# A change to a kernel

A Trainium2 kernel in Tile. Each change is traced through the code before it is run; then its result is given, and at the end why.

## The inputs

From the reference program:

~~~python
kernel_name = 'mk_gnn_ffn_d4_gnn_r32_202eb6'
~~~

The reference program's inputs, by name, type and shape:

~~~text
x: float32 [3125, 256]
src: int32 [50000]
dst: int32 [50000]
L0_gnn_W: float32 [256, 256]
L0_gnn_att_src: float32 [4, 64]
L0_gnn_att_dst: float32 [4, 64]
L0_gnn_bias: float32 [256]
L0_ffn_router_w: float32 [8, 256]
L0_ffn_w1: float32 [8, 256, 256]
L0_ffn_b1: float32 [8, 256]
L0_ffn_w2: float32 [8, 256, 256]
L0_ffn_b2: float32 [8, 256]
L1_gnn_W1: float32 [256, 256]
L1_gnn_a1_src: float32 [4, 64]
L1_gnn_a1_dst: float32 [4, 64]
L1_gnn_W2: float32 [256, 256]
L1_gnn_a2_src: float32 [1, 256]
L1_gnn_a2_dst: float32 [1, 256]
L1_ffn_U_i: float32 [256, 256]
L1_ffn_V_i: float32 [256, 256]
L1_ffn_b_i: float32 [256]
L1_ffn_U_f: float32 [256, 256]
L1_ffn_V_f: float32 [256, 256]
L1_ffn_b_f: float32 [256]
L1_ffn_U_c: float32 [256, 256]
L1_ffn_V_c: float32 [256, 256]
L1_ffn_b_c: float32 [256]
L1_ffn_U_o: float32 [256, 256]
L1_ffn_V_o: float32 [256, 256]
L1_ffn_b_o: float32 [256]
L2_gnn_W1: float32 [256, 256]
L2_gnn_b1: float32 [256]
L2_gnn_W2: float32 [256, 256]
L2_gnn_b2: float32 [256]
L2_gnn_W3: float32 [256, 256]
L2_gnn_b3: float32 [256]
L2_ffn_Wr: float32 [256, 8]
L2_ffn_br: float32 [8]
L2_ffn_ln_g: float32 [8, 256]
L2_ffn_ln_b: float32 [8, 256]
L2_ffn_W1: float32 [8, 256, 1024]
L2_ffn_b1: float32 [8, 1024]
L2_ffn_W2: float32 [8, 1024, 256]
L2_ffn_b2: float32 [8, 256]
L3_gnn_W: float32 [256, 256]
L3_ffn_Wg: float32 [256, 8]
L3_ffn_bg: float32 [8]
L3_ffn_W1: float32 [8, 256, 512]
L3_ffn_b1: float32 [8, 512]
L3_ffn_W2: float32 [8, 512, 256]
L3_ffn_b2: float32 [8, 256]
~~~

## The kernel

This version passes the check below. Parts that the changes do not touch are left out, as marked.

~~~python
from contextlib import ExitStack
import concourse.bass as bass
import concourse.tile as tile
from concourse import mybir
from concourse.ap import dram_disjoint_views
from concourse._compat import with_exitstack
from concourse.masks import make_identity
F32 = mybir.dt.float32
I32 = mybir.dt.int32
BF16 = mybir.dt.bfloat16
FP16 = mybir.dt.float16
AF = mybir.ActivationFunctionType
ALU = mybir.AluOpType
AX = mybir.AxisListType
PSUM = bass.MemoryType.PSUM
DRAM = bass.MemoryType.DRAM
P = 128
N = 3125
NT = 25
NP = NT * P
LAST = N - (NT - 1) * P
D = 256
KD = D // P
NH, HC = 4, 64
E = 8
EP, ET = 125, 400
DUMP = NP * NP
GRP = 5
# ... lines 29 to 35 stand in the diff
PE_ONLY, SP_ONLY = (mybir.EngineType.PE,), (mybir.EngineType.SP,)
GROUPS, CHUNK = 2, 49
ROUNDS = 5
SKIP = 20
TOL = 2.0**-16
# ... lines 41 to 43 left out
def spans(width):
    return [(t, min(width, NT - t)) for t in range(0, NT, width)]
def even_spans(width):
    count = -(-NT // width)
    cuts = [-(-NT * i // count) for i in range(count + 1)]
    return [(a, b - a) for a, b in zip(cuts, cuts[1:])]
class Net:
    def __init__(self, ctx, tc, w, out):
        self.tc, self.nc, self.w, self.out = tc, tc.nc, w, out
        nc = tc.nc
        const = ctx.enter_context(tc.tile_pool(name="const", bufs=1))
        dram = ctx.enter_context(tc.tile_pool(name="dram", bufs=1, space=DRAM))
        self.x = const.tile([P, NT, D], F32, name="x")
        self.ident = const.tile([P, P], F32, name="ident")
        make_identity(nc, self.ident)
        self.ones = const.tile([P, P], F32, name="ones")
# ... lines 60 to 66 stand in the diff
        nc.vector.memset(self.real, 1.0)
        nc.vector.tensor_reduce(self.real[:, NT - 1 :], self.ident[:, 0:LAST], AX.X, ALU.add)
        self.slots = dram.tile([E * EACH, D + 1], F32, name="slots")
        self.results = dram.tile([2 * NP + SLOTS * P, D], F32, name="results")
        self.after = const.tile([P, P], F32, name="after")
        nc.gpsimd.affine_select(
# ... lines 73 to 78 stand in the diff
        self.ctm = self.ct[0:DUMP, :].rearrange("(t p d) o -> p t (d o)", p=P, d=NP)
    def pool(self, ctx, name, bufs, **kw):
        if "space" not in kw:
            kw["reuse_waits"] = "tile"
        return ctx.enter_context(self.tc.tile_pool(name=name, bufs=bufs, **kw))
    def load(self, pool, name, shape, rearrange=None, **kw):
        t = pool.tile(shape, F32, name=name)
        src = self.w[name]
        self.nc.sync.dma_start(t, src.rearrange(rearrange, **kw) if rearrange else src)
        return t
    def load_matrix(self, pool, name, cols):
        return self.load(pool, name, [P, KD, cols], "(k p) o -> p k o", p=P)
# ... lines 91 to 98 left out
        for t0 in range(0, NT - 1, 6):
# ... lines 100 to 104 left out
        whole = min(n, NT - 1 - t0)
# ... lines 106 to 113 left out
        nc, few = self.nc, 5
# ... lines 115 to 140 left out
        pt = psum.tile([P, KD, P], F32, name="tp", padded_shape=[P, 512 // P, P])
# ... lines 142 to 152 left out
    def product(self, ps, xt, wt):
        for k in range(KD):
            self.nc.tensor.matmul(ps, xt[:, k, :], wt[:, k, :], start=(k == 0), stop=(k == KD - 1))
    def edges_by_window(self, ctx, c, keep):
        nc = self.nc
        psum = self.pool(ctx, "tabps", 2, space=PSUM)
        dram = self.pool(ctx, "tabdram", 1, space=DRAM)
# ... lines 160 to 164 left out
        runs = dram.tile([RUNS, 2 * P], I32, name="runs")
# ... lines 166 to 168 left out
        def number(name, pattern, rows=P, to=None, channel=0):
            shape = [rows] + [size for step, size in pattern]
            t = c.tile(shape, F32, name=name)
            nc.gpsimd.iota(
                t, pattern=pattern, base=0, channel_multiplier=channel,
                allow_small_or_imprecise_dtypes=True,
            )
            if to is None:
                return t
            short = to.tile(shape, FP16, name=name + "s")
            nc.vector.tensor_copy(short, t)
# ... lines 180 to 185 stand in the diff
        self.ones16 = keep.tile([P, 1], BF16, name="ones16")
        nc.vector.memset(self.ones16, 1.0)
        pickf = c.tile([EP, ET // PICK], F32, name="pickf")
        nc.vector.tensor_copy(pickf, picks)
        three = [EP, 2 * HALF, ET // PICK]
        below = c.tile(three, F32, name="below")
        nc.vector.tensor_tensor(
            below, pickf.unsqueeze(1).to_broadcast(three),
            starts[:EP, :].unsqueeze(2).to_broadcast(three), op=ALU.is_lt,
# ... lines 195 to 223 stand in the diff
                    nc.gpsimd.indirect_dma_start(
                        out=raw[:, i, j * P : (j + 1) * P].rearrange("p e c -> p (e c)"),
# ... lines 226 to 233 stand in the diff
        part = c.tile(sides, I32, name="part")
        low = c.tile(sides, F32, name="low")
        nc.vector.tensor_scalar(part, raw[:, :, :, 0], P - 1, None, op0=ALU.bitwise_and)
        nc.vector.tensor_copy(low, part)
        high = c.tile(sides, F32, name="high")
        nc.vector.tensor_scalar(part, raw[:, :, :, 0], 7, None, op0=ALU.logical_shift_right)
        nc.vector.tensor_copy(high, part)
        rel = c.tile(sides, F32, name="rel")
        nc.vector.tensor_copy(rel, raw[:, :, :, 1])
        for i in range(2):
            nc.vector.tensor_scalar(
                rel[:, i], rel[:, i], base[:, i : i + 1], None, op0=ALU.subtract
            )
        inside = c.tile(sides, F32, name="inside")
        nc.vector.tensor_scalar(inside, rel, 0.0, None, op0=ALU.is_ge)
        nc.vector.scalar_tensor_tensor(
            inside, rel, float(WIN), inside, op0=ALU.is_lt, op1=ALU.mult
        )
        key = c.tile(sides, F32, name="key")
        nc.vector.scalar_tensor_tensor(key, high, float(WIN), rel, op0=ALU.mult, op1=ALU.add)
        for t in (key, rel):
            nc.vector.scalar_tensor_tensor(t, t, 1.0, inside, op0=ALU.add, op1=ALU.mult)
            nc.vector.tensor_scalar(t, t, -1.0, None, op0=ALU.add)
        turned = []
        for name, of in (("relt", rel), ("lowt", low), ("keyt", key)):
            to = keep.tile([P, 2 * HALF, TILES], FP16, name=name)
            for i in range(2):
                pt = psum.tile([P, 512], F32, name="tabp")
                for j in range(TILES):
                    nc.tensor.transpose(
                        pt[:, j * HALF : (j + 1) * HALF], of[:, i, j * P : (j + 1) * P],
                        self.ident[:HALF, :HALF],
                    )
                nc.scalar.copy(
                    to[:, i * HALF : (i + 1) * HALF, :],
                    pt[:, : TILES * HALF].rearrange("p (j w) -> p w j", w=HALF),
                )
            turned.append(to)
        self.relt, self.lowt, self.keyt = turned
    def count_degrees(self, ctx, c):
# ... lines 274 to 278 left out
        nc.vector.tensor_scalar(out, odd, 0.0, float(WIN), op0=ALU.is_ge, op1=ALU.mult)
        nc.vector.tensor_add(odd, odd, out)
        pd = one.tile([P, 512], F32, name="pd")
        quarter = HALF // 10
        four = [P, quarter, 2 * WIN, 2 * TILES]
        pairs = relt.rearrange("p (q two) j -> p q (two j)", two=2)
        def some(q0):
            hot = c.tile(four, BF16, name=f"same{q0 // quarter % 2}")
            nc.vector.tensor_tensor(
                hot, pairs[:, q0 : q0 + quarter].unsqueeze(2).to_broadcast(four),
                self.rows32.unsqueeze(1).to_broadcast(four), op=ALU.is_equal,
            )
            for q in range(q0, q0 + quarter):
                t, r = divmod(q, 4)
                for j in range(2 * TILES):
                    nc.tensor.matmul(
                        pd[r * 32 : (r + 1) * 32, t : t + 1], hot[:, q - q0, :, j], self.ones16,
                        start=(j == 0), stop=(j == 2 * TILES - 1), tile_position=(0, r * 32),
# ... lines 297 to 309 stand in the diff
        for t0, n in spans(4):
            pr = psum.tile([P, 512], F32, name="tp")
            for j in range(n):
                nc.tensor.transpose(
                    pr[:, j * P : (j + 1) * P],
                    col[:, t0 + j : t0 + j + 1].to_broadcast([P, P]), self.ident,
                )
            nc.scalar.copy(to[:, t0 * P : (t0 + n) * P], pr[:, : n * P])
    def table(self, keep):
        nc = self.nc
        with ExitStack() as ctx:
            others = self.count_degrees(ctx, keep)
            acc = self.pool(ctx, "tabacc", 4, space=PSUM)
            lows = self.pool(ctx, "tablow", 2)
            hot = self.pool(ctx, "tabhot", 3)
            out = self.pool(ctx, "tabout", 2)
            keys = NT * WIN
            few, two = 8, 2
# ... lines 328 to 330 left out
                cols = out.tile([P, NT, block * WIN], F32, name="cols")
# ... lines 332 to 382 left out
            before = c.tile([P, P], F32, name="before")
# ... lines 384 to 420 left out
                    first = wk.tile([EP, block], F32, name="first")
                    nc.vector.tensor_scalar(first, prior[:, b], 0.0, None, op0=ALU.is_equal)
                    rel = wk.tile([EP, block], F32, name="rel")
# ... lines 424 to 434 left out
    def degrees(self, ctx, c, wk, di):
        nc = self.nc
        psum = self.pool(ctx, "degpsum", 1, space=PSUM)
        iota = c.tile([P, P], F32, name="iota")
# ... lines 439 to 451 left out
        pd = psum.tile([P, 512], F32, name="pd")
        eight = 8
        for t0 in range(0, ET, eight):
            hot = []
            for part, size in zip(parts, (NT, P)):
                three = [EP, eight, size]
                to = wk.tile(three, BF16, name=f"hot{size}")
                nc.vector.tensor_tensor(
                    to, iota[:EP, :size].unsqueeze(1).to_broadcast(three),
                    part[:, t0 : t0 + eight].unsqueeze(2).to_broadcast(three), op=ALU.is_equal,
                )
                hot.append(to)
            for i in range(eight):
                nc.tensor.matmul(
                    pd[:, :NT], hot[1][:, i, :], hot[0][:, i, :],
# ... lines 467 to 486 stand in the diff
        nc.sync.dma_start(wt[:, :, :D], self.w[name].rearrange("(k p) o -> p k o", p=P))
        for i, a in enumerate(att):
            row = self.load_row(pool, a, D)
            prod = pool.tile([P, KD, nh, D // nh], F32, name=a + "prod")
            nc.vector.tensor_mul(
                prod.rearrange("p k h c -> p k (h c)"), wt[:, :, :D],
                row.unsqueeze(1).to_broadcast([P, KD, D]),
            )
            nc.vector.tensor_reduce(
                wt[:, :, D + i * nh : D + (i + 1) * nh], prod, AX.X, ALU.add
            )
        return wt
    def values(self, psum, xt, wt, hv, t):
        ph = psum.tile([P, 512], F32, name="tp")
        cols = wt.shape[-1]
# ... lines 502 to 509 left out
        pt = psum.tile([P, 512], F32, name="tp")
# ... lines 511 to 515 left out
        pm = psum.tile([P, 512], F32, name="tp")
# ... lines 517 to 524 left out
        source = pool.tile(three, F32, name=name + "source")
        nc.scalar.activation(source, u, AF.Exp, scale=-0.8)
# ... lines 527 to 530 left out
        for t0, n in spans(5):
# ... lines 532 to 539 left out
        wide, two = 4, min(nh, 2)
        cpool = self.pool(ctx, name + "c", 5)
# ... lines 542 to 546 left out
                pq = psum.tile([P, 512], F32, name="tp")
# ... lines 548 to 556 left out
        for i, (t0, n) in enumerate(chunks):
# ... lines 558 to 591 left out
        pc = psum.tile([P, 512], F32, name="tp")
        nc.tensor.matmul(pc[:1, :1], count, self.ones[:, 0:1], start=True, stop=True)
        nc.vector.tensor_copy(self.flags[:, flag : flag + 1], pc[:1, :1])
    def attend4(self, ctx, name, psum, hv, prepared, loops, need, flag, done, ready=None):
# ... lines 596 to 598 left out
        two = self.pool(ctx, name + "two", 2)
        accp = self.pool(ctx, name + "acc", 2, space=PSUM)
        small, source, target = prepared
        dens = one.tile([P, NT, nh], F32, name=name + "dens")
        if loops:
            own = one.tile([P, NT, nh], F32, name=name + "own")
# ... lines 605 to 624 left out
            raw = one.tile([P, 3, 512], F32, name="raw")
# ... lines 626 to 629 left out
                pd = psum.tile([P, 4, P], F32, name="tp")
# ... lines 631 to 641 left out
                pn = psum.tile([P, 512], F32, name="tp")
# ... lines 643 to 670 left out
        two = self.pool(ctx, name + "two", 2)
        accp = self.pool(ctx, name + "acc", 6, space=PSUM)
        small, source, target = self.prepare(one, psum, name, 1, hv)
# ... lines 674 to 676 left out
            return [accp.tile([P, 512], F32, name="acc") for j in range(n)]
# ... lines 678 to 721 left out
                    xn = pw.tile([P, D], F32, name="xn")
                    self.normed(xn, x, stats, t)
                    xts[t] = pw.tile([P, KD, P], F32, name="xt")
# ... lines 725 to 735 left out
            def done(t, num, inv):
                rows = wk.tile([P, NH, HC], F32, name="rows")
                for h in range(NH):
                    nc.scalar.mul(rows[:, h, :], num[:, h, :], inv[:, h : h + 1])
                r = rows.rearrange("p h c -> p (h c)")
                nc.vector.tensor_add(r, r, bias)
                grown = wk.tile([P, D], F32, name="grown")
                nc.scalar.activation(grown, r, AF.Exp)
                nc.scalar.activation(r, r, AF.Relu)
                nc.vector.tensor_add(x[:, t, :], x[:, t, :], r)
                nc.vector.scalar_tensor_tensor(
                    x[:, t, :], grown, 1.0, x[:, t, :], op0=ALU.min, op1=ALU.add
                )
# ... lines 749 to 778 left out
                        xn = pw.tile([P, D], F32, name="xn")
                        self.normed(xn, x, stats, t)
                        xts[t] = pw.tile([P, KD, P], F32, name="xt")
# ... lines 782 to 785 left out
                    rows = wk.tile([P, NH, HC], F32, name="rows")
# ... lines 787 to 797 left out
            def done(t, num, inv):
                nc.vector.scalar_tensor_tensor(
                    x[:, t, :], num, inv, x[:, t, :], op0=ALU.mult, op1=ALU.add
                )
# ... lines 802 to 806 left out
        ph = psum.tile([P, 512], F32, name="tp")
# ... lines 808 to 811 left out
        for a, to in ((att[0], a_src), (att[1], a_dst)):
# ... lines 813 to 822 left out
        wide = 3
        cw = wide * P
        cpool = self.pool(ctx, name + "c", 6)
        one = self.pool(ctx, name + "one", 1)
        two = self.pool(ctx, name + "two", 2)
        accp = self.pool(ctx, name + "acc", 1, space=PSUM)
        psum = self.pool(ctx, name + "ps", 3, space=PSUM)
        for t0, n in spans(wide):
# ... lines 831 to 848 left out
                pt = psum.tile([P, nh, P], F32, name="tp", padded_shape=[P, NH, P])
# ... lines 850 to 864 left out
                    pt = psum.tile([P, 512], F32, name="tp")
# ... lines 866 to 894 left out
            raw = one.tile([HC + 1, NH, cw], F32, name="raw")
# ... lines 896 to 898 left out
                pt = psum.tile([P, NH, HC + 1], F32, name="tp", padded_shape=[P, NH, P])
# ... lines 900 to 907 left out
                rows = two.tile([P, NH, HC], F32, name="rows")
# ... lines 909 to 932 left out
                    xn = pw.tile([P, D], F32, name="xn")
                    self.normed(xn, x, stats, t)
                    xt = pw.tile([P, KD, P], F32, name="xt")
# ... lines 936 to 938 left out
            def done(t, rows):
                r = rows.rearrange("p h c -> p (h c)")
                nc.vector.tensor_add(r, r, bias)
                neg = wk.tile([P, D], F32, name="neg")
                nc.vector.tensor_scalar(neg, r, 0.0, None, op0=ALU.min)
                nc.scalar.activation(neg, neg, AF.Exp)
                nc.vector.tensor_scalar(r, r, 0.0, -1.0, op0=ALU.max, op1=ALU.add)
                nc.vector.tensor_add(r, r, neg)
                nc.vector.tensor_add(x[:, t, :], x[:, t, :], r)
            self.attend(ctx, "gen_g0a", NH, True, hv, scores, done)
    def gnn1_general(self):
        nc, x = self.nc, self.x
        with ExitStack() as ctx:
# ... lines 952 to 956 left out
            with ExitStack() as first:
                c1 = self.pool(first, "gen_g1const1", 1)
                hv1, scores1 = self.layer_tiles(c1, "gen_g1a", NH)
                with ExitStack() as inner:
# ... lines 961 to 966 left out
                    for t in range(NT):
                        xn = pw.tile([P, D], F32, name="xn")
                        self.normed(xn, x, stats, t)
                        xt = pw.tile([P, KD, P], F32, name="xt")
                        self.transposed(psum, xt, xn)
                        self.project(pw, psum, xt, t, wt, att, NH, hv1, scores1)
                psum2 = self.pool(first, "gen_g1ps2", 1, space=PSUM)
                def between(t, rows):
                    r = rows.rearrange("p h c -> p (h c)")
                    nc.vector.tensor_scalar(r, r, 0.0, None, op0=ALU.max)
                    xt = wk.tile([P, KD, P], F32, name="ht")
                    self.transposed(psum2, xt, r)
                    self.project(wk, psum2, xt, t, wt2, att2, 1, hv2, scores2)
                self.attend(first, "gen_g1a", NH, False, hv1, scores1, between)
            def done(t, rows):
                nc.vector.tensor_add(
# ... lines 983 to 1039 stand in the diff
            disc = c.tile([P, NT], F32, name="disc")
            if loops:
                nc.gpsimd.tensor_tensor(disc, self.deg, self.expo, op=ALU.pow)
                dis = other.tile([P, NP], F32, name="dis")
            else:
                experts.open_weights(0)
                experts.open_weights(1)
                some = c.tile([P, NT], F32, name="some")
                nc.vector.tensor_scalar(some, self.deg, -1.0, 0.0, op0=ALU.add, op1=ALU.is_gt)
                nc.vector.tensor_scalar(disc, self.deg, -1.0, 1.0, op0=ALU.add, op1=ALU.max)
                nc.gpsimd.tensor_tensor(disc, disc, self.expo, op=ALU.pow)
# ... lines 1051 to 1057 stand in the diff
                xts[t] = wk.tile([P, KD, P], F32, name="xt")
                if bias is not None:
                    nc.vector.tensor_add(x[:, t, :], x[:, t, :], bias)
                return self.transposed(psum, xts[t], xn)
            def use(t):
# ... lines 1063 to 1074 stand in the diff
                        a = agg[:, f, :w]
# ... lines 1076 to 1086 stand in the diff
                experts.open_weights(0)
            def add(t, acc):
                nc.vector.scalar_tensor_tensor(
                    x[:, t, :], acc, disc[:, t : t + 1], x[:, t, :], op0=ALU.mult, op1=ALU.add
                )
# ... lines 1092 to 1098 stand in the diff
        J = D // Q
        W = NG * J
        G, L = GROUPS, CHUNK
        T = G * R * L
        with ExitStack() as ctx:
            c = self.pool(ctx, name + "const", 1)
            us = self.load(c, "lstm_u", [P, KD, Q, W], "(k p) q g j -> p k q (g j)", p=P)
            vs = self.load(c, "lstm_v", [P, KD, Q, W], "p k q g j -> p k q (g j)")
            bs = c.tile([P, W], F32, name="bs")
            for q in range(Q):
                row = self.w["lstm_b"][:, q].rearrange("o g j -> o (g j)")
# ... lines 1110 to 1139 left out
                    xn = wk.tile([P, D], F32, name="xn")
# ... lines 1141 to 1163 left out
                    first = wk.tile([P, 2, J], F32, name="first")
# ... lines 1165 to 1241 left out
            with ExitStack() as inner:
                hall = self.pool(inner, name + "all", 1).tile([P, KD, NP], F32, name="hall")
                nc.gpsimd.memset(hall[:, :, T:], 0.0)
                for k in range(KD):
                    nc.vector.tensor_scalar(
                        hall[:, k, :T].rearrange("p (b g s) -> p g s b", g=G, s=L),
                        hist[:, :, :, k, :], 0.5, None, op0=ALU.mult,
                    )
                psum = self.pool(inner, name + "outps", 4, space=PSUM)
                for t in range(NT):
                    po = psum.tile([P, 512], F32, name="po")
                    for k in range(KD):
                        nc.tensor.transpose(
                            po[:, k * P : (k + 1) * P], hall[:, k, t * P : (t + 1) * P], self.ident
                        )
                    xs = x[:, t, :].rearrange("p (q k r) -> p k q r", k=KD, r=R)
# ... lines 1258 to 1263 stand in the diff
                 few=2):
        self.net, self.nc, self.tc, self.name, self.hid = net, net.nc, net.tc, name, hid
        self.names = (w1, w2)
        self.own, self.keep, self.weighted, self.store = gain is not None, keep_tokens, weighted, store
        nc = self.nc
        self.ctx, self.few, self.mats = ctx, few, [None, None]
        c = self.c = net.pool(ctx, name + "const", 1)
        self.router = net.load_matrix(c, router, E)
        self.bias = net.load_row(c, bias, E) if bias else None
# ... lines 1273 to 1280 left out
        self.first = c.tile([P, E], F32, name="first")
        self.upto = c.tile([P, E], F32, name="upto")
# ... lines 1283 to 1296 left out
        self.share = c.tile([P, NT, 2], F32, name="share")
# ... lines 1298 to 1305 left out
        for i, (each, base) in enumerate(((FOUR, 0), (P // FOUR, 0), (P // FOUR, P))):
            number = c.tile([P, E], F32, name=f"number{i}")
            nc.gpsimd.iota(
                number, pattern=[[-each, E]], base=base, channel_multiplier=1,
                allow_small_or_imprecise_dtypes=True,
            )
            mine = self.whose[:, i, :]
            nc.vector.tensor_scalar(mine, number, 0.0, None, op0=ALU.is_ge)
            nc.vector.scalar_tensor_tensor(
                mine, number, float(each), mine, op0=ALU.is_lt, op1=ALU.mult
            )
            nc.vector.tensor_mul(number, number, mine)
            nc.vector.tensor_reduce(self.behind[:, i : i + 1], number, AX.X, ALU.add)
        self.earlier = c.tile([P, E, E], F32, name="earlier")
        nc.vector.memset(self.earlier, 0.0)
        for e in range(1, E):
            nc.vector.memset(self.earlier[:, e, 0:e], 1.0)
    def begin(self, ctx):
        self.wk = self.net.pool(ctx, self.name + "front", 2)
        self.big = self.net.pool(ctx, self.name + "frontrows", 4 // self.few)
        self.nc.vector.tensor_copy(self.upto, self.first)
    def open_weights(self, which):
        nc, size = self.nc, 2 * self.hid
        with self.tc.using_default_side("right"):
            pool = self.net.pool(self.ctx, self.name + f"w{which}", 1)
            t = self.mats[which] = pool.tile([P, E * size], F32, name="w")
        for e in range(E):
            nc.sync.dma_start(
                t[:, e * size : (e + 1) * size].rearrange("p (k o) -> p k o", k=size // self.cols(which)),
                self.net.w[self.names[which]][e].rearrange("(k p) o -> p k o", p=P),
            )
    def cols(self, which):
        return D if which else self.hid
    def normalized(self, src, dsts):
        nc, n = self.nc, len(src)
# ... lines 1341 to 1352 left out
    def front(self, psum, t0, n):
        nc, net, wk, x = self.nc, self.net, self.wk, self.net.x
        few = self.few
        ts = slice(t0, t0 + n)
        src = [x[:, t, :] for t in range(t0, t0 + n)]
        got = {}
        def norm():
            rows = got["rows"] = self.big.tile([P, few, 2, D + 1], F32, name="rows")
# ... lines 1361 to 1376 left out
            pl = psum.tile([P, 512], F32, name="tp")
# ... lines 1378 to 1399 left out
            pr = psum.tile([P, 512], F32, name="tp")
# ... lines 1401 to 1420 left out
            nc.vector.tensor_copy(got["rows"][:, :n, :, D], self.rows_to[:, ts, :])
        def clear():
# ... lines 1423 to 1439 left out
                zeros = self.big.tile([P, few, 2, D + 1], F32, name="rows")
# ... lines 1441 to 1444 left out
            for i, (m, size) in enumerate(((FOUR * E, 1), (P, FOUR), (P, FOUR))):
                nc.gpsimd.indirect_dma_start(
                    out=view.rearrange("(b r) d -> b (r d)", r=size),
                    out_offset=bass.IndirectOffsetOnAxis(ap=to[:m, i : i + 1], axis=0),
                    in_=zeros[:m, : size * (D + 1)], in_offset=None,
                )
        def send(j):
            t = t0 + j
            m = P if t < NT - 1 else LAST
            for r in range(2):
                nc.gpsimd.indirect_dma_start(
                    out=net.slot_views[(2 * t + r) % len(net.slot_views)],
                    out_offset=bass.IndirectOffsetOnAxis(ap=self.sloti[:m, t, r : r + 1], axis=0),
                    in_=got["rows"][:m, j, r, :], in_offset=None,
                )
        pieces = [norm] + [lambda j=j: turn(j) for j in range(n)] + [route, place]
        if t0 + n == NT:
            pieces.append(clear)
        return pieces + [lambda j=j: send(j) for j in range(n)]
    def schedule(self, pool):
        nc = self.nc
        count = pool.tile([P, E], F32, name="count")
        nc.vector.tensor_sub(count, self.upto, self.first)
        whole = pool.tile([P, E], I32, name="whole")
        nc.vector.tensor_scalar(whole, count, float(P - 1), None, op0=ALU.add)
        nc.vector.tensor_scalar(whole, whole, 7, None, op0=ALU.logical_shift_right)
        tiles = pool.tile([P, E], F32, name="tiles")
        nc.vector.tensor_copy(tiles, whole)
# ... lines 1473 to 1477 left out
        number = pool.tile([P, SLOTS], F32, name="number")
        nc.gpsimd.iota(
            number, pattern=[[1, SLOTS]], base=0, channel_multiplier=0,
            allow_small_or_imprecise_dtypes=True,
        )
        experts = pool.tile([P, E], F32, name="experts")
        nc.gpsimd.iota(
            experts, pattern=[[1, E]], base=0, channel_multiplier=0,
# ... lines 1486 to 1502 left out
        left = pool.tile([P, SLOTS], F32, name="left")
# ... lines 1504 to 1508 left out
        nc.vector.tensor_scalar(self.valid, left, self.place, None, op0=ALU.is_gt)
# ... lines 1510 to 1522 left out
        nc.vector.tensor_scalar(start, start, float(P), None, op0=ALU.mult)
# ... lines 1524 to 1544 left out
        share = self.share
# ... lines 1546 to 1556 left out
        nc, net, tc, x = self.nc, self.net, self.tc, self.net.x
        hid = self.hid
        nhc = hid // P
        wide = min(hid, 512)
# ... lines 1561 to 1594 left out
                xt = st["xt"] = wk.tile([P, KD, P], F32, name="xt")
                pt = psum.tile([P, 512], F32, name="tp")
# ... lines 1597 to 1609 left out
                to = st["to"] = wk.tile([P, 1], I32, name="to")
# ... lines 1611 to 1635 left out
                    pt = pst.tile([P, 512], F32, name="pt")
# ... lines 1637 to 1646 left out
                py = psy.tile([P, 512], F32, name="py")
# ... lines 1648 to 1660 left out
                pt = psum.tile([P, 512], F32, name="tp")
# ... lines 1662 to 1664 left out
                pb = psum.tile([P, 512], F32, name="tp")
# ... lines 1666 to 1676 left out
                got = rp.tile([P, 3, 2, D], F32, name="got")
# ... lines 1678 to 1702 left out
def first_experts(net, ctx, name):
    return Experts(
        net, ctx, name, 256, "L0_ffn_router_w", "L0_ffn_w1", "L0_ffn_b1", "L0_ffn_w2",
        "L0_ffn_b2", keep_tokens=True, few=4,
    )
def last_blocks(net, name):
    with ExitStack() as part:
        f2 = Experts(
            net, part, "f2" + name, 1024, "L2_ffn_Wr", "L2_ffn_W1", "L2_ffn_b1", "L2_ffn_W2",
            "L2_ffn_b2", bias="L2_ffn_br", gain="L2_ffn_ln_g", shift="L2_ffn_ln_b",
# ... lines 1713 to 1719 stand in the diff
        f3 = Experts(
# ... lines 1721 to 1727 stand in the diff
    net.zero_table()
    net.build_table()
    with ExitStack() as part:
        f0 = first_experts(net, part, "f0general")
        net.gnn0_general()
        with ExitStack() as ctx:
            psum = net.pool(ctx, "gen_f0ps", 2, space=PSUM)
            f0.begin(ctx)
            for t0, n in spans(4):
# ... lines 1737 to 1745 left out
    net = Net(ctx, tc, w, out)
# ... lines 1747 to 1788 left out
    for part, to in (("U", "lstm_u"), ("V", "lstm_v"), ("b", "lstm_b")):
# ... lines 1790 to 1813 left out
~~~

## The check

Each version is built for the chip and then run in the instruction-level simulator with its race detector on. The run must end, and the outputs must be finite and agree with the reference within bounds. A version can fail by a data race, a semaphore race, a deadlock, NaN or inf, wrong values, a read of memory that it has not written, or a refusal by the build. The simulator fills memory that was never written with NaN and refuses most reads of bytes that still belong to an earlier tile. Tile gives a tile its slot at its first write; tiles of one tag take their slots in the order in which the code first writes them, while other ready work may be reordered; a deadlock over slots is found when the kernel is built.

## Change 1, to the kernel above

~~~diff
--- before.py
+++ after.py
@@ -29,7 +29,12 @@
 WIN, HALF = 16, 100
 CAP, RUN, PICK = 384, 32, 25
 TILES = CAP // P
-RUNS = -(-(EP * ET // RUN + 1 + (TILES - 1) * (P // RUN)) // 16) * 16
+GROUP, MANY = 32, 5
+QUAD = P // GROUP
+APART = 16
+GROUPED = (NT - APART) * QUAD
+BEHIND = 22
+RUNS = -(-(EP * ET // RUN + 1 + (MANY - 1) * (P // RUN)) // 16) * 16
 EACH = NP + P
 FOUR = 4
 SLOTS = (2 * N + E * (P - 1)) // P
@@ -60,7 +65,7 @@
         nc.vector.memset(self.ones, 1.0)
         self.expo = const.tile([P, NT], F32, name="expo")
         nc.vector.memset(self.expo, -0.5)
-        self.flags = const.tile([1, 5], F32, name="flags")
+        self.flags = const.tile([1, 6], F32, name="flags")
         nc.vector.memset(self.flags, 0.0)
         self.deg = const.tile([P, NT], F32, name="deg")
         self.real = const.tile([P, NT], F32, name="real")
@@ -73,6 +78,14 @@
             out=self.after, in_=self.ones, compare_op=ALU.is_gt, fill=0.0, base=0,
             pattern=[[1, P]], channel_multiplier=-1,
         )
+        self.from_ = const.tile([P, GROUPED, MANY], I32, name="from")
+        self.within = const.tile([P, GROUPED, MANY], F32, name="within")
+        self.places = const.tile([P, GROUP], F32, name="places")
+        nc.gpsimd.iota(
+            self.places, pattern=[[1, GROUP]], base=0, channel_multiplier=0,
+            allow_small_or_imprecise_dtypes=True,
+        )
+        self.rows = [dram.tile([NP, D], F32, name=f"rows{i}") for i in range(4)]
         self.ct = dram.tile([DUMP + P, 1], F32, name="ct")
         self.slot_views = dram_disjoint_views(self.slots, 8)
         self.result_views = dram_disjoint_views(self.results, 4)
@@ -180,6 +193,8 @@
             return short
         starts = number("starts", [[WIN, 2 * HALF]])
         base = number("base", [[WIN * HALF, 2]], HALF, channel=WIN)
+        base32 = number("basegroup", [[0, 1]], GROUPED, channel=GROUP)
+        nc.vector.tensor_scalar(base32, base32, float(APART * P), None, op0=ALU.add)
         self.keys3 = number("keys3", [[1, NT * WIN], [0, TILES]], to=keep)
         self.keys6 = number("keys6", [[1, P], [0, 2 * TILES]], to=keep)
         self.rows32 = number("rows32", [[1, 2 * WIN], [0, 2 * TILES]], to=keep)
@@ -195,29 +210,38 @@
         )
         some = c.tile([EP, 2 * HALF], F32, name="some")
         nc.vector.tensor_reduce(some, below, AX.X, ALU.add)
-        row = c.tile([HALF, 2], I32, name="row")
-        first = c.tile([HALF, 2], F32, name="first")
+        row = c.tile([HALF, 3], I32, name="row")
+        first = c.tile([HALF, 3], F32, name="first")
+        nc.vector.memset(first, 0.0)
         ps = psum.tile([P, 512], F32, name="tabp")
         for i in range(2):
             nc.tensor.matmul(
                 ps[:HALF, i : i + 1], some[:, i * HALF : (i + 1) * HALF], self.ones[:EP, 0:1],
                 start=True, stop=True,
             )
-        nc.vector.tensor_scalar(
-            first, ps[:HALF, :2], float(PICK), float(-PICK), op0=ALU.mult, op1=ALU.add
-        )
+        two = GROUP // WIN
+        nc.tensor.matmul(
+            ps[:GROUPED, 2:3], some[:, APART * P // WIN :: two], self.ones[:EP, 0:1],
+            start=True, stop=True,
+        )
+        for m, cut in ((HALF, slice(0, 2)), (GROUPED, slice(2, 3))):
+            nc.vector.tensor_scalar(
+                first[:m, cut], ps[:m, cut], float(PICK), float(-PICK),
+                op0=ALU.mult, op1=ALU.add,
+            )
         nc.vector.tensor_scalar(first, first, 0.0, None, op0=ALU.max)
         nc.vector.tensor_copy(row, first)
         nc.vector.tensor_scalar(row, row, RUN.bit_length() - 1, None, op0=ALU.logical_shift_right)
-        rows = c.tile([HALF, 2, TILES], I32, name="rows")
-        for j in range(TILES):
+        rows = c.tile([HALF, 3, MANY], I32, name="rows")
+        for j in range(MANY):
             nc.vector.tensor_scalar(
                 rows[:, :, j], row, float(j * P // RUN), None, op0=ALU.add
             )
-        return runs, rows, base, psum
-    def edges_by_column(self, c, keep, after, runs, rows, base, psum):
+        return runs, rows, (base, base32), psum
+    def edges_by_column(self, c, keep, after, runs, rows, bases, psum):
         nc = self.nc
         raw = c.tile([HALF, 2, CAP, 2], I32, name="raw")
+        raw32 = c.tile([GROUPED, MANY * P, 2], I32, name="rawgroup")
         with self.tc.issue_after(self.last_pow):
             for i in range(2):
                 for j in range(TILES):
@@ -226,8 +250,45 @@
                         out_offset=None, in_=runs,
                         in_offset=bass.IndirectOffsetOnAxis(ap=rows[:, i, j : j + 1], axis=0),
                     )
+            for j in range(MANY):
+                nc.gpsimd.indirect_dma_start(
+                    out=raw32[:, j * P : (j + 1) * P].rearrange("p e c -> p (e c)"),
+                    out_offset=None, in_=runs,
+                    in_offset=bass.IndirectOffsetOnAxis(
+                        ap=rows[:GROUPED, 2, j : j + 1], axis=0
+                    ),
+                )
         with self.tc.issue_after(after):
-            self.numbers_by_column(c, keep, raw, base, psum)
+            self.numbers_by_column(c, keep, raw, bases[0], psum)
+            self.numbers_by_group(c, keep, raw32, bases[1], psum)
+    def numbers_by_group(self, c, keep, raw, base, psum):
+        nc = self.nc
+        sides = [GROUPED, MANY * P]
+        source = c.tile(sides, F32, name="source")
+        nc.vector.tensor_copy(source, raw[:, :, 0])
+        nc.vector.tensor_scalar(source, source, 0.0, None, op0=ALU.max)
+        rel = c.tile(sides, F32, name="relgroup")
+        nc.vector.tensor_copy(rel, raw[:, :, 1])
+        nc.vector.tensor_scalar(rel, rel, base, None, op0=ALU.subtract)
+        inside = c.tile(sides, F32, name="insidegroup")
+        nc.vector.tensor_scalar(inside, rel, 0.0, None, op0=ALU.is_ge)
+        nc.vector.scalar_tensor_tensor(
+            inside, rel, float(GROUP), inside, op0=ALU.is_lt, op1=ALU.mult
+        )
+        self.found = keep.tile([GROUPED, 1], F32, name="found")
+        nc.vector.tensor_reduce(self.found, inside, AX.X, ALU.add)
+        nc.vector.scalar_tensor_tensor(rel, rel, 1.0, inside, op0=ALU.add, op1=ALU.mult)
+        nc.vector.tensor_scalar(rel, rel, -1.0, None, op0=ALU.add)
+        for of, to in ((source, self.from_), (rel, self.within)):
+            pt = psum.tile([P, 512], F32, name="tabp")
+            for j in range(MANY):
+                nc.tensor.transpose(
+                    pt[:, j * GROUPED : (j + 1) * GROUPED], of[:, j * P : (j + 1) * P],
+                    self.ident[:GROUPED, :GROUPED],
+                )
+            nc.vector.tensor_copy(
+                to, pt[:, : MANY * GROUPED].rearrange("p (j w) -> p w j", w=GROUPED)
+            )
     def numbers_by_column(self, c, keep, raw, base, psum):
         nc = self.nc
         sides = [HALF, 2, CAP]
@@ -297,13 +358,25 @@
                     )
         def sums():
             nc.vector.tensor_scalar(self.deg, pd[:, :NT], 1.0, None, op0=ALU.add)
-            matched = c.tile([P, 1], F32, name="matched")
-            nc.vector.tensor_reduce(matched, pd[:, :NT], AX.X, ALU.add)
+            matched = c.tile([P, 2], F32, name="matched")
+            nc.vector.tensor_reduce(matched[:, 0:1], pd[:, :NT], AX.X, ALU.add)
+            nc.vector.tensor_reduce(matched[:, 1:2], pd[:, APART:NT], AX.X, ALU.add)
             pm = one.tile([P, 512], F32, name="pm")
-            nc.tensor.matmul(pm[:1, :1], matched, self.ones[:, 0:1], start=True, stop=True)
+            for i in range(2):
+                nc.tensor.matmul(
+                    pm[:1, i : i + 1], matched[:, i : i + 1], self.ones[:, 0:1],
+                    start=True, stop=True,
+                )
+            nc.tensor.matmul(
+                pm[:1, 2:3], self.found, self.ones[:GROUPED, 0:1], start=True, stop=True
+            )
             nc.vector.tensor_scalar(
                 self.flags[:, 0:1], pm[:1, :1], -1.0, float(EP * ET), op0=ALU.mult, op1=ALU.add
             )
+            left = self.flags[:, 5:6]
+            nc.vector.tensor_copy(left, pm[:1, 2:3])
+            nc.vector.tensor_sub(left, pm[:1, 1:2], left)
+            nc.vector.tensor_scalar(left, left, 0.0, None, op0=ALU.max)
         return [lambda q0=q0: some(q0) for q0 in range(0, HALF, quarter)] + [sums]
     def on_all_partitions(self, to, col, psum):
         nc = self.nc
@@ -467,20 +540,25 @@
                     start=(t0 + i == 0), stop=(t0 + i == ET - 1),
                 )
         nc.vector.tensor_scalar(self.deg, pd[:, :NT], 1.0, None, op0=ALU.add)
-    def table_columns(self, pool, t0, n, width, loops):
+    def table_columns(self, pool, t0, n, width, loops, few=GRP):
         nc = self.nc
         groups = []
-        for g in range(NT // GRP):
-            c = pool.tile([P, GRP, width], F32, name="c")
+        for s in range(0, NT, few):
+            m = min(few, NT - s)
+            c = pool.tile([P, few * width], F32, name="c").rearrange("p (s d) -> p s d", s=few)
             nc.sync.dma_start(
-                c[:, :, : n * P], self.ctm[:, g * GRP : (g + 1) * GRP, t0 * P : (t0 + n) * P]
+                c[:, :m, : n * P], self.ctm[:, s : s + m, t0 * P : (t0 + n) * P]
             )
             for t in range(t0, t0 + n):
-                if loops and t // GRP == g:
-                    own = c[:, t % GRP, (t - t0) * P : (t - t0 + 1) * P]
+                if loops and s <= t < s + m:
+                    own = c[:, t - s, (t - t0) * P : (t - t0 + 1) * P]
                     nc.vector.tensor_add(own, own, self.ident)
             groups.append(c)
-        return [groups[s // GRP][:, s % GRP, : n * P] for s in range(NT)]
+        return [groups[s // few][:, s % few, : n * P] for s in range(NT)]
+    def put_rows(self, to, src, t0, n):
+        self.nc.scalar.dma_start(
+            to[t0 * P : (t0 + n) * P, :].rearrange("(t p) d -> p t d", p=P), src[:, t0 : t0 + n, :]
+        )
     def attention_weights(self, pool, name, att, nh):
         nc = self.nc
         wt = pool.tile([P, KD, D + 2 * nh], F32, name=name + "x")
@@ -983,57 +1061,74 @@
                     x[:, t, :], x[:, t, :], rows.rearrange("p h c -> p (h c)")
                 )
             self.attend(ctx, "gen_g1b", 1, False, hv2, scores2, done)
-    def convolve(self, cpool, accp, loops, hs, done):
-        nc = self.nc
+    def convolve(self, cpool, accp, loops, hs, done, apart=None):
         wide = 4
-        for t0, n in spans(wide):
+        dense = apart.start if apart else NT
+        step = 0
+        for t0 in range(0, dense, wide):
+            n = min(wide, dense - t0)
             cols = self.table_columns(cpool, t0, n, wide * P, False)
             acc = [accp.tile([P, wide * P], F32, name=f"acc{f}") for f in range(KD)]
             for s in range(NT):
                 for f in range(KD):
                     lhs = hs[:, s, f * P : (f + 1) * P]
-                    nc.tensor.matmul(
+                    self.nc.tensor.matmul(
                         acc[f][:, : n * P], lhs, cols[s], start=(s == 0), stop=(s == NT - 1)
                     )
                     if loops and t0 <= s < t0 + n:
                         cut = slice((s - t0) * P, (s - t0 + 1) * P)
-                        nc.tensor.matmul(
+                        self.nc.tensor.matmul(
                             acc[f][:, cut], lhs, self.ident, start=False, stop=(s == NT - 1),
                             skip_group_check=True,
                         )
+                step += 1
+                if apart:
+                    apart.upto(step / (dense / wide * NT))
             done(t0, n, acc)
-    def convolve_rows(self, cpool, accp, loops, hs, done, ready):
-        nc = self.nc
-        wide = 4
-        for t0, n in spans(wide):
-            cols = self.table_columns(cpool, t0, n, wide * P, False)
-            for t in range(t0, t0 + n):
-                cut = slice((t - t0) * P, (t - t0 + 1) * P)
-                acc = accp.tile([P, wide * P], F32, name=f"acc{t % KD}")
-                for s in range(NT):
+        if apart:
+            apart.upto(2)
+    def convolve_rows(self, cpool, accp, loops, hs, done, ready, apart=None):
+        nc = self.nc
+        wide = 2
+        dense = apart.start if apart else NT
+        step = 0
+        for t0 in range(0, dense, wide):
+            n = min(wide, dense - t0)
+            cols = self.table_columns(cpool, t0, n, wide * P, False, few=4 * GRP // wide)
+            acc = [accp.tile([P, 4 * P], F32, name=f"acc{t}") for t in range(n)]
+            for s in range(NT):
+                for t in range(n):
                     nc.tensor.matmul(
-                        acc[:, :D], cols[s][:, cut], hs[:, s, :],
+                        acc[t][:, :D], cols[s][:, t * P : (t + 1) * P], hs[:, s, :],
                         start=(s == 0), stop=(s == NT - 1 and not loops),
                     )
+                step += 1
+                if apart:
+                    apart.upto(step / (-(-dense // wide) * NT))
+            for t in range(n):
                 if loops:
-                    nc.tensor.matmul(acc[:, :D], self.ident, hs[:, t, :], start=False, stop=True)
-                done(t, acc[:, :D])
-                if t % 2 == 1 or t == NT - 1:
-                    ready(t - t % 2, t % 2 + 1)
-    def gcn(self, name, weights, biases, loops, experts):
+                    nc.tensor.matmul(
+                        acc[t][:, :D], self.ident, hs[:, t0 + t, :], start=False, stop=True
+                    )
+                done(t0 + t, acc[t][:, :D])
+            ready(t0, n)
+        if apart:
+            apart.upto(2)
+    def gcn(self, name, weights, biases, loops, experts, gather=True):
         nc, x = self.nc, self.x
         with ExitStack() as ctx:
             c = self.pool(ctx, name + "const", 1)
             last = self.pool(ctx, name + "hs", 1)
-            wk = self.pool(ctx, name + "work", 4)
-            cpool = self.pool(ctx, name + "c", 5)
+            cpool = self.pool(ctx, name + "c", 3)
             accp = self.pool(ctx, name + "acc", 2, space=PSUM)
-            psum = self.pool(ctx, name + "ps", 4, space=PSUM)
+            psum = self.pool(ctx, name + "ps", 3, space=PSUM)
+            places = Gathered.pools(self, ctx, name) if gather else None
             experts.begin(ctx)
             inner = ctx.enter_context(ExitStack())
+            wk = self.pool(inner, name + "work", 4)
             if len(weights) > 1:
                 other = self.pool(inner, name + "hs2", 1)
-                aggs = self.pool(inner, name + "agg", 3)
+                aggs = self.pool(inner, name + "agg", 2)
             wts = [self.load_matrix(c, w, D) for w in weights]
             bs = [self.load(c, b, [P, KD]) for b in biases[:-1]]
             bias = self.load_row(c, biases[-1], D) if biases else None
@@ -1051,7 +1146,11 @@
                 nc.vector.tensor_mul(disc, disc, some)
             stats = self.norm_stats(c, x)
             hs = last.tile([P, NT, D], F32, name="hs")
+            rows = list(self.rows) if loops else self.rows[3:]
             xts = {}
+            def put(src, t0, n):
+                if gather:
+                    self.put_rows(rows[0], src, t0, n)
             def turn(t):
                 xn = wk.tile([P, D], F32, name="xn")
                 self.normed(xn, x, stats, t)
@@ -1063,12 +1162,19 @@
                 ph = psum.tile([P, 512], F32, name="tp")
                 self.product(ph[:, :D], xts[t], wts[0])
                 nc.scalar.mul(hs[:, t, :], ph[:, :D], disc[:, t : t + 1])
+                if t % 5 == 4:
+                    put(hs, t - 4, 5)
             self.in_line(turn, use)
             if loops:
                 self.on_all_partitions(dis, disc, psum)
             for i in range(len(weights) - 1):
                 after = (other, last)[i].tile([P, NT, D], F32, name="hs")
-                def done(t0, n, acc, i=i, after=after):
+                source = rows.pop(0)
+                def next_layer(t, xt, i=i, after=after):
+                    po = psum.tile([P, 512], F32, name="tp")
+                    self.product(po[:, :D], xt, wts[i + 1])
+                    nc.scalar.mul(after[:, t, :], po[:, :D], disc[:, t : t + 1])
+                def done(t0, n, acc, i=i, after=after, next_layer=next_layer):
                     w = n * P
                     agg = aggs.tile([P, KD, 4 * P], F32, name="agg")
                     for f in range(KD):
@@ -1076,11 +1182,26 @@
                         nc.vector.tensor_mul(a, acc[f][:, :w], dis[:, t0 * P : t0 * P + w])
                         nc.scalar.activation(a, a, AF.Relu, bias=bs[i][:, f : f + 1])
                     for j in range(n):
-                        t = t0 + j
-                        po = psum.tile([P, 512], F32, name="tp")
-                        self.product(po[:, :D], agg[:, :, j * P : (j + 1) * P], wts[i + 1])
-                        nc.scalar.mul(after[:, t, :], po[:, :D], disc[:, t : t + 1])
-                self.convolve(cpool, accp, loops, hs, done)
+                        next_layer(t0 + j, agg[:, :, j * P : (j + 1) * P])
+                    put(after, t0, n)
+                def done_apart(t, acc, i=i, after=after, next_layer=next_layer):
+                    agg = wk.tile([P, D], F32, name="xn")
+                    nc.scalar.mul(agg, acc, disc[:, t : t + 1])
+                    pt = psum.tile([P, 512], F32, name="tp")
+                    xt = wk.tile([P, KD, P], F32, name="xt")
+                    for k in range(KD):
+                        cut = slice(k * P, (k + 1) * P)
+                        nc.tensor.transpose(pt[:, cut], agg[:, cut], self.ident)
+                        nc.scalar.activation(
+                            xt[:, k, :], pt[:, cut], AF.Relu, bias=bs[i][:, k : k + 1]
+                        )
+                    next_layer(t, xt)
+                    put(after, t, 1)
+                apart = (
+                    Gathered(self, places, source, hs, loops, APART, 25.4, 245.0, done_apart)
+                    if gather else None
+                )
+                self.convolve(cpool, accp, loops, hs, done, apart)
                 hs = after
             inner.close()
             if loops:
@@ -1092,7 +1213,15 @@
             def ready(t0, n):
                 for piece in experts.front(psum, t0, n):
                     piece()
-            self.convolve_rows(cpool, accp, loops, hs, add, ready)
+            def add_apart(t, acc):
+                add(t, acc)
+                if t % 2 == 1 or t == NT - 1:
+                    ready(t - t % 2, t % 2 + 1)
+            apart = (
+                Gathered(self, places, rows[0], hs, loops, APART + 2, 33.0, 270.0, add_apart)
+                if gather else None
+            )
+            self.convolve_rows(cpool, accp, loops, hs, add, ready, apart)
     def recurrence(self, name, general=False):
         nc, x = self.nc, self.x
         Q, R, NG = 4, 32, 3
@@ -1258,6 +1387,62 @@
                     nc.vector.tensor_add(
                         xs, xs, po[:, :D].rearrange("p (k q r) -> p k q r", k=KD, r=R)
                     )
+class Gathered:
+    def __init__(self, net, places, rows, hs, loops, start, each, whole, done):
+        self.net, self.rows, self.hs, self.loops, self.done = net, rows, hs, loops, done
+        self.pool, self.hots, self.psum = places
+        self.start, self.each, self.whole = start, each, whole
+        self.todo = [
+            (t, g, j) for t in range(start, NT) for j in range(MANY) for g in range(QUAD)
+        ]
+        self.got, self.next = [], start
+        self.fetch(BEHIND)
+    @staticmethod
+    def pools(net, ctx, name):
+        return (
+            net.pool(ctx, name + "edge", BEHIND), net.pool(ctx, name + "hot", 1),
+            net.pool(ctx, name + "edgeacc", 1, space=PSUM),
+        )
+    def fetch(self, upto):
+        for t, g, j in self.todo[len(self.got) : upto]:
+            tile = self.pool.tile([P, D], F32, name="edge")
+            index = self.net.from_[:, (t - APART) * QUAD + g, j : j + 1]
+            self.net.nc.gpsimd.indirect_dma_start(
+                out=tile, out_offset=None, in_=self.rows,
+                in_offset=bass.IndirectOffsetOnAxis(ap=index, axis=0),
+            )
+            self.got.append(tile)
+    def upto(self, share):
+        while self.next < NT and (self.next + 1 - self.start) * self.each <= share * self.whole - 5:
+            self.tile(self.next)
+            self.next += 1
+    def tile(self, t):
+        net, nc = self.net, self.net.nc
+        four = [P, QUAD * MANY, GROUP]
+        hot = self.hots.tile(four, F32, name="hot")
+        w = (t - APART) * QUAD
+        within = net.within[:, w : w + QUAD, :].rearrange("p g j -> p (g j)")
+        nc.vector.tensor_tensor(
+            hot, within.unsqueeze(2).to_broadcast(four),
+            net.places.unsqueeze(1).to_broadcast(four), op=ALU.is_equal,
+        )
+        acc = self.psum.tile([P, 512], F32, name="edgeacc")
+        if self.loops:
+            nc.tensor.matmul(
+                acc[:, :D], net.ident, self.hs[:, t, :], start=True, stop=False,
+                skip_group_check=True,
+            )
+        base = (t - self.start) * QUAD * MANY
+        for j in range(MANY):
+            for g in range(QUAD):
+                n = base + j * QUAD + g
+                nc.tensor.matmul(
+                    acc[g * GROUP : (g + 1) * GROUP, :D], hot[:, g * MANY + j, :], self.got[n],
+                    start=(j == 0 and not self.loops), stop=(j == MANY - 1),
+                    tile_position=(0, g * GROUP), skip_group_check=True,
+                )
+                self.fetch(n + 1 + BEHIND)
+        self.done(t, acc[:, :D])
 class Experts:
     def __init__(self, net, ctx, name, hid, router, w1, b1, w2, b2, bias=None, gain=None,
                  shift=None, keep_tokens=False, weighted=True, store=False,
@@ -1713,7 +1898,7 @@
         )
         net.gcn(
             "g2" + name, [f"L2_gnn_W{i}" for i in (1, 2, 3)], [f"L2_gnn_b{i}" for i in (1, 2, 3)],
-            True, f2,
+            True, f2, gather=not name,
         )
         f2.run()
     with ExitStack() as part:
@@ -1721,7 +1906,7 @@
             net, part, "f3" + name, 512, "L3_ffn_Wg", "L3_ffn_W1", "L3_ffn_b1", "L3_ffn_W2",
             "L3_ffn_b2", bias="L3_ffn_bg", weighted=False, store=True,
         )
-        net.gcn("g3" + name, ["L3_gnn_W"], [], False, f3)
+        net.gcn("g3" + name, ["L3_gnn_W"], [], False, f3, gather=not name)
         f3.run()
 def general(net):
     net.load_x()
~~~

### Trace

1. The hunks, in order.
 - Constants: GROUP=32, MANY=5, QUAD=4, APART=16, GROUPED=(25-16)*4=36, BEHIND=22; RUNS now uses MANY.
 - `flags` grows to [1, 6].
 - New const tiles `from_`, `within` [128,36,5], `places` [128,32]; four DRAM `rows` tiles [3200,256].
 - `edges_by_window`: `base32`, a third column of `row`/`first`, `rows` [100,3,5].
 - `edges_by_column`: `raw32` [36,640,2], five more gathers, `numbers_by_group`.
 - `sums`: second reduce, three matmuls into `pm`, flag 5.
 - `table_columns` takes `few`; `put_rows` is new.
 - `convolve`, `convolve_rows`, `gcn`: dense part up to `apart.start`, remaining tiles by `Gathered`; pool sizes change.
 - `Gathered`: edge pool of 22, hot pool of 1, one PSUM buffer.
 - `last_blocks`: `gather=not name`.

2. RUNS. EP*ET/RUN = 50000/32 = 1562.5. Old: 1562.5+1+8 = 1571.5, rounded up to 1584. New: 1562.5+1+16 = 1579.5, and ceil(1579.5/16)=99 gives 1584 again. Does the last gather stay inside? `first` is at most PICK*count-PICK, below 50000, so row ≤ 1561; plus 4*4=16 gives 1577. A gather row of `runs` holds 256 I32, i.e. 128 edge pairs, at a row stride of RUN=32 edges. 1577 is below 1584, so it is in bounds. Tail content depends on left-out lines, but the extent equals the old one.

3. Group starts. `starts` has step 16, width 200. `some[:, 128::2]` has (200-128)/2 = 36 columns, equal to GROUPED, at starts 2048, 2080, ... . `ps[:36, 2:3]` is another column of the same bank, a single matmul with start and stop. Does its start disturb columns 0 and 1? By the Trainium skill's page on PSUM, `first_mm` clears bits and not data, and those groups are complete. `first` is memset whole, so partitions 36..99 of column 2 are defined. `row`, `rows[:, :, j]` [100,3] agree in shape.

4. `base32`: `number("basegroup", [[0, 1]], 36, channel=32)` gives [36,1], then +2048. Partition w has 2048+32w. `rel` is destination minus base, so it matches the group w, and `tensor_scalar(rel, rel, base, ...)` takes a [36,1] pointer scalar.

5. Gather into `raw32[:, j*P:(j+1)*P]` is 256 I32 per partition, index `rows[:36, 2, j]`. Five windows of 128 edges, 640 edges, start at the found run. A group of 32 destinations averages 512 edges from 50000/3125=16 per node, plus up to 25+31 before the group. Does the count fit? A group with more makes `found` fall short of the degree sum, and flag 5 becomes positive. Who consumes flag 5 is in left-out lines; the existing flags hold five slots and the final selection is in the omitted last lines, which the diff leaves unchanged. The random-degree spread is sqrt(512)=23: 512+56 is 568 against 640, three deviations; the maximum over 36 groups could be about 560, plus at most 56 is 616. It fits if edges are drawn uniformly.

6. Transposes. `pt[:, j*36:(j+1)*36]`, 5*36=180 columns, in one bank. The rearrange `p (j w) -> p w j` gives [128,36,5], equal to both targets. `from_` is I32 written from PSUM F32 by VectorE into SBUF, fine. `source` is integers below 3200, max'ed with 0. Non-edge tail values of -1 become row 0, and `rel` becomes -1 outside, so the hot row is zero. Is row 0 finite? It is hs[0]. Do padding sources reach rows above 3124? Rows up to 3199 exist.

7. Order of `self.found`. It is made in `numbers_by_group`, called from `edges_by_column`; `sums` is a closure run later. `count_degrees` is called in `table`, and `self.relt` which it reads is made by the same call, so `found` exists too. `keep` tile lives through `table`, as `relt` does. The reduce of `pd[:, 16:25]` sums destinations 2048 up; `matched` both columns are written before the matmuls.

8. Pool names. `name="edge"`, tag `edge`, 22 slots of 1 KiB = 22 KiB. `hot` is 20*32*4 = 2560 B. `c` is now viewed: `few*width`. In `convolve`: 5*512*4 = 10 KiB. In `convolve_rows`: few=10, width=256, again 10 KiB, three groups. So NT/few = 5 groups of c are needed per dense block in `convolve`, with bufs=3. Do five groups in three slots deadlock? `table_columns` writes all five groups by DMA before the matmuls; group 3 takes group 0's slot only after its readers, matmuls s=0..4, which do not depend on group 3. The DMAs wait on the sync queue; matmuls only need earlier groups. With `loops` false passed, no VectorE add intervenes. The old version had 5 slots. Is another DMA on sync stuck behind and needed by those matmuls? Weights opened are ahead or unneeded; `put_rows` is on scalar. No cycle from that.

9. PSUM banks in gcn. acc: tags acc0, acc1 at 2 bufs = 4; ps 3; edgeacc 1; total 8. In `convolve_rows`, tiles `acc{t}` with t<2, same tags and [P,512]. `front` uses `tp` only. At 8 it fits.

10. Gathered's slot cycle. First fetch 22; `tile(t)` uses `got[n]` then `fetch(n+1+22)`. Item n+22 takes the slot of item n, whose reader is the matmul just issued. todo order is t, j, g; `n = base + j*QUAD + g` matches. At n=0, `fetch(23)` adds item 22. `hot[:, g*MANY + j]` matches `p g j`. At the layer change, a second Gathered fetches 22 new tiles; all earlier ones have been read, since `upto(2)` makes 2*245-5=485 against 9*25.4=228.6. For the last: 7*33=231 against 535. All tiles are done.

11. Sources in DRAM. For loops, `rows` starts as four tiles; put(hs) goes to rows[0]; then `source = rows.pop(0)` precedes `done`, and put(after) goes to the new rows[0]. Closure `put` reads `rows` late, so it sees rows1. Layer 2: source=rows1, put to rows2. The last uses rows[0]=rows2. For g3, rows[3:]: only rows3. hs put at t%5==4, t=24 last, covers 25 tiles. `after` put: dense tiles 0..15 in four spans of 4, apart ones singly. Every row is written before the next gather, and Tile tracks the DRAM dependency.

12. Matmul accumulation with loops. The identity matmul has start=True over 128 partitions, columns 0..255, then 32-partition matmuls with start=False add. Without loops, j=0 start=True in each quadrant clears only its quadrant. Are these different row tiles in one bank? hot is K=128, so the row tile is one; column tiles vary at 0/32/64/96. Output partitions match `tile_position`. The F32 transposed identity is fine.

13. `convolve_rows` loops term. The old line was `hs[:, t, :]`; new `hs[:, t0 + t, :]` with local t. Dense = 18, 9 spans of 2. `ready(t0, 2)` covers 0..17. add_apart from 18: t=19 gives ready(18,2); ... t=23 ready(22,2); t=24 ready(24,1). Interleaving: could `apart.upto` run `ready(18,2)` before dense `ready(16,2)`? share reaches 1 at step 225, where 270-5=265 ≥ 231, so all apart tiles, t=24 included at share 236/270=0.874, run at step 197 of 225, i.e. in span index 7 (t0=14). So `front(24,1)` runs before dense tiles 14..17 are ready. `clear` is appended when `t0 + n == NT`, and the slots are allocated by `upto`, a running count. `clear` writes zeros to rows at positions from `to`, computed in left-out lines 1423-1444.

14. Does `clear` depend on final counts? It is emitted at the last front because it fills the free slots behind each expert: `FOUR*E`, `P` by FOUR, using `whose`, `behind`, and presumably `upto`. If it runs at step 197, tiles 14..17 are routed afterwards, so `upto` was not final and later sends land in slots `clear` zeroes. As sends after the clear overwrite zeros, the data would stand if ordered. Does Tile order them? `slots` is reached through `dram_disjoint_views(self.slots, 8)`, which declares views independent; `clear`'s `view` is in a left-out line. `send` uses view (2t+r)%8, so Tile draws no direct edge between a clear through one view and later sends of the other seven. Before, clear wrote only slots beyond all tokens, disjoint from all sends; now slots 14..17's 512 tokens take (1024 rows over 8 experts, about 128 each) lie exactly behind the early `upto`, in the cleared range. Both are DRAM writes to the same bytes.

15. Recheck the count of step 13: each=33.0, whole=270, start=18. t=24: (7)*33=231 ≤ share*270-5 needs share ≥ 0.8741; step ≥ 196.7 of 225. Span 7 covers steps 176..200, so `ready(14,2)` and `ready(16,2)` come after. This holds for g2 and g3 alike. Remaining safety would rest on `clear`'s view overlapping all others for the tracker, in unseen lines.

16. Weighing. The sums, PSUM, slot cycle and DRAM rows close. The open fault is the early `clear`: its zeros and the later sends of tiles 14..17 meet in the same slot rows through views declared disjoint. The likeliest first report is a race on DRAM; lost tokens, hence wrong values, would be the second form.

Verdict before the run: it fails with a data race (chance of passing: 22 in 100).

### Result

The version produced NaN or inf.

~~~text
NonfiniteError: slots_76 has 15934 nan elements, 48.4375%
~~~

## Trying a fix

Steps 13 and 14 found the early `clear`. The 15934 NaNs, 48.4375% of 128 x 257, are 62 whole rows of `slots_76`: later `upto` growth left padding beyond the cleared stretch. Tile 24 must come last; holding it in `Gathered.upto` leaves `front` unchanged for both experts.

~~~diff
--- before.py
+++ after.py
@@ -1414,5 +1414,6 @@
             self.got.append(tile)
     def upto(self, share):
-        while self.next < NT and (self.next + 1 - self.start) * self.each <= share * self.whole - 5:
+        end = NT if share > 1 else NT - 1
+        while self.next < end and (self.next + 1 - self.start) * self.each <= share * self.whole - 5:
             self.tile(self.next)
             self.next += 1
~~~

Inside the dense loops the share never exceeds 1, so tile 24 waits for `apart.upto(2)`, after `ready(16, 2)`. `clear` then sees the final `upto`, and its rows are again disjoint from every send. All edge fetches for tile 24 already fit in the 22 slots, and no space is added. What remains is a fault hidden behind the NaN, such as a group needing more than 640 edges or a race in the interleaved fronts. Chance of passing: 82 in 100.

The patched version passed the check.

The pass confirms that `clear` came too early. It does not test the link to `slots_76` separately, and the patched version was not run on a chip. "Tile 24 must come last" is too strong: only the fill must follow the last `place`. The cure gives up tile 24's overlap, also in `convolve`, which has no `clear`; holding it only for `convolve_rows` would do. Disjointness from every send rests on left-out lines. So does the step that `place` raises `upto` and `clear` reads it: the printed `begin` and `schedule` only show that `upto` starts at `first` and ends as `first` plus the count.

## Why change 1 failed

The fill must follow the last `place`. Before the change, `convolve_rows` took the tiles in ascending order, so `t0 + n == NT` named the last front. The three scatters write 32 + 512 + 512 = 1056 rows, some of them twice: 128 to 131 distinct rows per expert.

On a chip those rows would hold whatever DRAM held, column D from `rows_to` included. Their later use is left out, so harm is unsettled (not run).

The trace in hindsight. Steps 13 and 15 counted the early `clear` correctly. Step 14 went wrong in asking only what the zeros do to later sends: "the data would stand if ordered". It assumed that the fill has no other duty. The late tiles add about as many rows per expert as the fill covers, so padding behind the final counts stays unwritten. With memory that starts as NaN, that was predictable. The close of step 15 repeats the error: it rests the remaining safety on how `clear`'s view is tracked, but ordering the fill against the sends would leave the same rows unwritten.

The race in step 14 rests on `view`, whose definition is left out, and the message names no race. The overlap of fill and late sends is real in the row ranges, but likely not what was reported. The patched version does not have it, because the counts are final when `clear` is issued.

Step 6 took tail edges to be -1, which no printed line shows. Step 5 supposed a uniform draw of edges. Step 2 carried 1562.5 where `EP * ET // RUN` gives 1562; the sums are 1571 and 1579, and both still round up to 1584. None of these bears on this result.

To carry over. When a change reorders the tiles that feed a running count, check every action tied to the last index rather than the last call, and ask both what it overwrites too early and what it no longer fills.
